# A change to a kernel

A Trainium2 kernel in raw Bass. Each change is traced through the code before it is run; then its result is given, and at the end why.

## The inputs

The reference program's inputs, by name, type and shape:

~~~text
x: float32 [8, 100, 1024]
ctx_2048: float32 [8, 722, 1024]
L0_attn_Wq: float32 [1024, 1024]
L0_attn_Wk: float32 [1024, 1024]
L0_attn_Wv: float32 [1024, 2048]
L0_attn_Wg: float32 [1024, 2048]
L0_attn_Wo: float32 [2048, 1024]
L0_attn_g_norm_weight: float32 [256]
L0_xattn_wq: float32 [1024, 2048]
L0_xattn_wk: float32 [1024, 512]
L0_xattn_wv: float32 [1024, 512]
L0_xattn_wo: float32 [2048, 1024]
L0_xattn_wk_ctx: float32 [1024, 512]
L0_xattn_wv_ctx: float32 [1024, 512]
L0_xattn_q_norm_w: float32 [128]
L0_xattn_k_norm_w: float32 [128]
L0_ffn_w_gate: float32 [4096, 1024]
L0_ffn_w_up: float32 [4096, 1024]
L0_ffn_w_down: float32 [1024, 4096]
~~~

## The kernel

This version passes the check below. Parts that the changes do not touch are left out, as marked.

~~~python
from contextlib import ExitStack
import numpy as np
import concourse.bass as bass
from concourse import mybir
F32 = mybir.dt.float32
F32R = mybir.dt.float32r
ALU = mybir.AluOpType
ACT = mybir.ActivationFunctionType
AX = mybir.AxisListType
ds = bass.ds
P = 128
B, T, D = 8, 100, 1024
# ... lines 13 to 16 left out
QH_N, KV_N, HD = 16, 4, 128
GRP = QH_N // KV_N
CTX = 722
KEYS = CTX + T
# ... lines 21 to 27 left out
RING = 4
KC = -(-KEYS // P)
LASTC = KEYS - (KC - 1) * P
# ... lines 31 to 34 left out
U_V = U_QK + QH_N + KV_N
# ... lines 36 to 62 left out
def unit_matmuls(c, pe, slot, bank, xh, xl, before=None, k_first=False):
# ... lines 64 to 93 left out
def phase_constants(c, nc):
    with nc.Block() as block:
# ... lines 96 to 100 left out
        def _(pool):
# ... lines 102 to 104 left out
            pool.memset(c.ONES_HD[:], 1.0 / HD)
            pool.memset(c.EPS5[:], 1e-5)
            pool.memset(c.EPS6[:], 1e-6)
def phase_context(c, nc):
    with ExitStack() as ctx:
        sb = lambda name, shape, dt=F32: ctx.enter_context(nc.sbuf_tensor(name, shape, dt))
        sem = lambda name: ctx.enter_context(nc.semaphore(name))
# ... lines 112 to 116 left out
        KS = room[:, at:at + 2 * KV_N * CA].rearrange("p (e v t) -> p e v t", e=2, v=KV_N)
# ... lines 118 to 123 left out
        VS = sb("VS", [P, 3, KV_N * HD])
        chunk_in, chunk_hi, chunk_lo = sem("chunk_in"), sem("chunk_hi"), sem("chunk_lo")
        k_raw, k_sq, k_sq_hi, k_sq_lo, k_var, k_ln, k_rs, k_out = (sem(n) for n in (
            "k_raw", "k_sq", "k_sq_hi", "k_sq_lo", "k_var", "k_ln", "k_rs", "k_out"))
        v_raw, v_out, v_stored = sem("v_raw"), sem("v_out"), sem("v_stored")
        k_stored = [sem("k_stored0"), sem("k_stored1")]
# ... lines 130 to 132 left out
        with nc.Block() as block:
# ... lines 134 to 144 left out
            def _(sp):
# ... lines 146 to 150 left out
                def store(b, e):
# ... lines 152 to 157 left out
                    for t in range(3):
                        rows = min(P, w - t * P)
                        dst = c.vscr[ds(b, 1), :, 0:rows, 3 * e + t, :]
                        sp.dma_start(dst.rearrange("a v p d -> p (a v) d"),
                                     VS[0:rows, t, :].rearrange("p (v d) -> p v d", v=KV_N)
# ... lines 163 to 188 left out
            def _(act):
# ... lines 190 to 196 left out
                def body(b, last):
                    for e in range(2):
                        w, n0 = width[e], 4 * e
                        for h in range(KV_N):
# ... lines 201 to 212 left out
                        for h in range(KV_N):
# ... lines 214 to 217 left out
                act.preload_act_table_set("natural_log_exp_and_others")
# ... lines 219 to 293 left out
            def _(pe):
# ... lines 295 to 325 left out
                with pe.Fori(0, B) as b:
                    for e in range(2):
                        pe.wait_ge(chunk_lo, 2 * b + (e + 2))
                        for h in range(KV_N):
# ... lines 330 to 337 left out
def phase_retention(c, nc):
    with ExitStack() as ctx:
        sb = lambda name, shape, dt=F32: ctx.enter_context(nc.sbuf_tensor(name, shape, dt))
        sem = lambda name: ctx.enter_context(nc.semaphore(name))
# ... lines 342 to 357 left out
        (x_hi, x_lo, turned, roped, qk_hi, qk_lo, v_hi, v_lo, s_raw, s_masked, s_hi, s_lo,
         gated, o_raw, o_sq, o_sq_sum, o_var, o_ln, o_rs, o_gated, o_normed, o_hi, o_lo, wo_raw,
         r_added, r_summed, mean) = (sem("r_" + n) for n in names)
# ... lines 361 to 373 left out
        with nc.Block() as block:
# ... lines 375 to 382 left out
            def _(act):
# ... lines 384 to 389 left out
                def head(i, first):
# ... lines 391 to 413 left out
                    act.preload_act_table_set("natural_log_exp_and_others")
# ... lines 415 to 620 left out
class LayerNorm:
    def __init__(self, c, nc, ctx, name, SQ, Y, Z):
        sem = lambda n: ctx.enter_context(nc.semaphore(name + n))
        self.c, self.SQ, self.Y, self.Z = c, SQ, Y, Z
        (self.centred, self.squared, self.sq_used, self.ln, self.rs, self.newton, self.normed,
         self.hi, self.lo) = (sem(n) for n in (
# ... lines 627 to 643 left out
    def scalar(self, act, split=True):
# ... lines 645 to 654 left out
        act.preload_act_table_set("natural_log_exp_and_others")
# ... lines 656 to 708 left out
def phase_result(c, nc):
    with ExitStack() as ctx:
        sb = lambda n, shape, dt=F32: ctx.enter_context(nc.sbuf_tensor("e_" + n, shape, dt))
        norm = LayerNorm(c, nc, ctx, "e_", sb("SQ", [P, 4, HALF]), sb("Y", [P, NT])[:],
                         sb("Z", [P, NT])[:])
        stored = ctx.enter_context(nc.semaphore("e_stored"))
        with nc.Block() as block:
# ... lines 716 to 728 left out
            def _(sp):
                for h in range(2):
                    for k in range(0, KT, 2):
                        sp.wait_ge(norm.normed, KT * h + k + 2)
                        cols = slice(h * HALF, (h + 1) * HALF)
                        sp.dma_start(c.out[:, k:k + 2, cols],
                                     c.R[:, k:k + 2, cols]).then_inc(stored, 16)
                sp.wait_ge(stored, 16 * KT)
def phase_heads(c, nc):
    HEADS = QH_N + KV_N
    TURNS = HEADS // 4
    with ExitStack() as ctx:
        sb = lambda n, shape, dt=F32: ctx.enter_context(nc.sbuf_tensor("h_" + n, shape, dt))
        sem = lambda n: ctx.enter_context(nc.semaphore("h_" + n))
# ... lines 743 to 746 left out
        squared, sq_hi, sq_lo, taken, var, ln, rs, roped, out = (sem(n) for n in (
# ... lines 748 to 777 left out
                        pe.wait_ge(c.w_lo, 4 * i + (U_QK + j + 1))
                        unit_matmuls(c, pe, j % 2, 2 * (j % 2), c.XH, c.XL,
                                     (lambda h, k: norm.wait_inputs(pe, h, k))
                                     if j == 0 else None)
                        if not (first and j == 0):
                            variance((j - 1) % 4, i if j > 0 else i - 1)
                turn(0, True)
                with pe.Fori(1, TURNS) as i:
                    turn(i, False)
                variance(3, TURNS - 1)
            @block.scalar
            def _(act):
                def root(j, i):
                    act.wait_ge(var, 4 * i + (j + 2))
                    act.wait_ge(out, 4 * i + (j + 1))
                    rsqrt_from(c, act, halves(RS[:, j % 2, :]), banks2(c, 4 + 2 * (j % 2)),
                               c.EPS6[:], ln, 4 * i + (j + 3)).then_inc(rs, 1)
                act.activation(ONE[:], c.ONES_HD[:], ACT.Copy)
                norm.scalar(act)
                def turn(i, first):
                    for j in range(4):
                        split_hi(c, act, U_QK + j + 2, i, 1)
                        act.wait_ge(sq_lo, 4 * i + (j + 1))
                        act.activation(halves(SQ[:]), banks2(c, 2 * (j % 2)),
                                       ACT.Square).then_inc(squared, 1)
                        act.wait_ge(squared, 4 * i + (j + 1))
                        act.wait_ge(var, 4 * i + (j + 1))
                        act.activation(SQH[:], SQ[:], ACT.Copy).then_inc(sq_hi, 1)
                        if not (first and j == 0):
                            root((j - 1) % 4, i if j > 0 else i - 1)
                turn(0, True)
                with act.Fori(1, TURNS) as i:
                    turn(i, False)
                root(3, TURNS - 1)
            @block.vector
            def _(dve):
                def finish(j, i):
                    dve.wait_ge(roped, 4 * i + (j + 1))
                    dve.wait_ge(rs, 4 * i + (j + 1))
                    dve.tensor_tensor(c.QX[:, ds(4 * NT * i + j * NT, NT)], T1[:, j % 2, :],
                                      RS[:, j % 2, :], ALU.mult).then_inc(out, 1)
                norm.vector(dve)
                def turn(i, first):
                    for j in range(4):
                        split_lo(c, dve, U_QK + j + 2, i, 1)
                        dve.wait_ge(squared, 4 * i + (j + 1))
                        for h in range(2):
                            bank = c.PS[:, 2 * (j % 2) + h, 0:HALF].rearrange(
                                "p (b t) -> p b t", t=T)
                            cols = slice(h * HALF, (h + 1) * HALF)
                            t1 = T1[:, j % 2, cols].rearrange("p (b t) -> p b t", t=T)
                            t2 = T2[:, cols].rearrange("p (b t) -> p b t", t=T)
                            dve.scalar_tensor_tensor(
                                out=t1, in0=bank, scalar=c.NW[:, ds(4 * i + j, 1)],
                                in1=c.COS[:].unsqueeze(1).broadcast_to([P, 4, T]), op0=ALU.mult,
                                op1=ALU.mult)
                            for lo in (0, 64):
                                hi = 64 - lo
                                ins = dve.scalar_tensor_tensor(
                                    out=t2[lo:lo + 64], in0=bank[hi:hi + 64],
                                    scalar=c.NW[lo:lo + 64, ds(4 * i + (HEADS + j), 1)],
                                    in1=c.SIN[lo:lo + 64].unsqueeze(1).broadcast_to([64, 4, T]),
                                    op0=ALU.mult, op1=ALU.mult)
                        ins.then_inc(taken, 1)
                        dve.wait_ge(taken, 4 * i + (j + 3))
                        dve.tensor_tensor(T1[:, j % 2, :], T1[:, j % 2, :], T2[:],
                                          ALU.add).then_inc(roped, 1)
                        dve.wait_ge(sq_hi, 4 * i + (j + 1))
                        dve.tensor_tensor(SQL[:], SQ[:], SQH[:].bitcast(F32),
                                          ALU.subtract).then_inc(sq_lo, 1)
                        if first and j == 0:
                            dve.wait_ge(roped, 1)
                        else:
                            finish((j - 1) % 4, i if j > 0 else i - 1)
                            dve.wait_ge(out, 4 * i + (j + 2))
                turn(0, True)
                with dve.Fori(1, TURNS) as i:
                    turn(i, False)
                finish(3, TURNS - 1)
def phase_self_kv(c, nc):
# ... lines 858 to 864 stand in the diff
                for v in range(KV_N):
                    sp.dma_start(c.kscr[:, v, :, CTX:KEYS].rearrange("b p t -> p b t"),
                                 c.QX[:, (QH_N + v) * NT:(QH_N + v + 1) * NT]
                                 .rearrange("p (b t) -> p b t", t=T)).then_inc(stored, 16)
                sp.wait_ge(stored, 16 * KV_N)
                sp.dma_start(c.KRAW[:], c.kscr[0, 0]).then_inc(c.k_in, 16)
                weight_stream(c, sp, U_V // 2 + 2, 1)
                for m in range(2):
                    sp.wait_ge(copied, m + 1)
                    for v in range(2):
                        for lo, hi, chunk, row in ((0, P - SELF_P, SELF_C, SELF_P),
                                                   (P - SELF_P, T, SELF_C + 1, 0)):
                            sp.dma_start(
# ... lines 878 to 884 stand in the diff
                    for s in range(2):
                        pe.wait_ge(c.w_lo, U_V + 2 * m + s + 1)
                        value_matmuls(c, pe, s, 4 * m)
            @block.scalar
            def _(act):
                for j in range(4):
                    split_hi(c, act, U_V + j + 2)
            @block.vector
            def _(dve):
                for m in range(2):
                    split_lo(c, dve, U_V + 2 * m + 2)
                    split_lo(c, dve, U_V + 2 * m + 3)
                    dve.wait_ge(c.unit_done, U_V + 2 * m + 2 - U_RET)
                    dve.tensor_copy(VT[:, m].rearrange("p (g b) n -> p g (b n)", b=2),
                                    c.PS[0:T, 4 * m:4 * m + 4, :]).then_inc(copied, 1)
def phase_attention(c, nc):
    with ExitStack() as ctx:
# ... lines 902 to 908 stand in the diff
            dims = "abc"[:len(shape)]
            views = [x[:].rearrange("p k t -> p (k t)")[:, at[0]:at[0] + n].rearrange(
                f"p ({' '.join(dims)}) -> p {' '.join(dims)}",
                **dict(zip(dims, shape))) for x in (c.XH, c.XL)]
            at[0] += n
            return views
        KHL = room(2, KEYS)
# ... lines 916 to 925 stand in the diff
        (v_in, tables, k_hi, k_lo, v_hi, v_lo, q_hi, q_lo, m_raw, maxed, diag, s_raw,
         exped, e_hi, e_lo, weighed, ln, inverted, newton, o_out, zeroed) = (sem(n) for n in (
             "v_in", "tables", "k_hi", "k_lo", "v_hi", "v_lo", "q_hi", "q_lo", "m_raw",
             "maxed", "diag", "s_raw", "exped", "e_hi", "e_lo", "weighed", "ln", "inverted",
             "newton", "o_out", "zeroed"))
        SCALE = float(HD) ** -0.5
        qx = c.QX[:].rearrange("p (h n) -> p h n", n=NT)
        rows = [P] * (KC - 1) + [LASTC]
        MAXIMA_AT = (1, 2, 4, 5)
        KEYS_AT, VALUES_AT = 0, 4
        OUTPUT_AT = 2
        def query_view(b, v):
            return qx[:, GRP * v:GRP * (v + 1), ds(b * T, T)]
        def heads(ap):
            return ap.rearrange("p (h t) -> p h t", h=GRP)
        def after(b, v, last):
            if v + 1 < KV_N:
                return b, v + 1
            return None if last else (b + 1, 0)
        def before(b, v, first):
            if v > 0:
                return b, v - 1
            return None if first else (b - 1, KV_N - 1)
        def chunk_no(b, v, k):
            return KV_N * KC * b, KC * v + k
        def every_batch(eng, body):
            body(0, True, False)
            with eng.Fori(1, B - 1) as b:
                body(b, False, False)
            body(B - 1, False, True)
# ... lines 956 to 961 stand in the diff
                pool.sem_inc(maxed, 2)
                pool.sem_inc(diag, 2)
                pool.sem_inc(exped, RING)
                pool.sem_inc(e_lo, RING)
                pool.sem_inc(weighed, KC)
                pool.sem_inc(o_out, 1)
                def values_lo(b, v):
                    pool.wait_ge(v_hi, 4 * b + (v + 1))
                    pool.tensor_tensor(VHL[1][:, v % 2, :], VRAW[:].rearrange("p k d -> p (k d)"),
                                       VHL[0][:, v % 2, :].bitcast(F32),
                                       ALU.subtract).then_inc(v_lo, 1)
                def diagonal(b, v, j):
                    pool.wait_ge(maxed, 16 * b + (4 * v + j + 3))
                    pool.tensor_tensor(DG[:, v % 2, j * T:(j + 1) * T], c.ID[0:T, 0:T],
                                       MX[:, j % 2:j % 2 + 1].broadcast_to([T, T]),
                                       ALU.mult).then_inc(diag, 1)
                def body(b, first, last):
                    for v in range(KV_N):
                        if (nxt := after(b, v, last)) is not None:
                            for j in range(GRP):
                                diagonal(*nxt, j)
                            values_lo(*nxt)
                for j in range(GRP):
                    diagonal(0, 0, j)
                values_lo(0, 0)
                every_batch(pool, body)
# ... lines 988 to 993 stand in the diff
                            sp.wait_ge(k_lo, 4 * b + (v + 1))
                            sp.dma_start(KRAW[:], c.kscr[ds(b, 1), v]
                                         .rearrange("a p t -> (a p) t")).then_inc(k_in, 16)
                        sp.wait_ge(v_lo, 4 * b + (v + 1))
                        sp.dma_start(VRAW[:, 0:KC - 1, :], c.vscr[ds(b, 1), v, :, 0:KC - 1, :]
                                     .rearrange("a p k d -> (a p) k d")).then_inc(v_in, 16)
                        sp.dma_start(VRAW[0:LASTC, KC - 1, :],
                                     c.vscr[ds(b, 1), v, 0:LASTC, KC - 1, :]
                                     .rearrange("a p d -> (a p) d")).then_inc(v_in, 16)
                every_batch(sp, body)
            @block.tensor
            def _(pe):
                def maxima_scores(b, v, j):
                    if j == 0:
                        pe.wait_ge(q_hi, 4 * b + (v + 1))
                    pe.wait_ge(maxed, 16 * b + (4 * v + j + 1))
                    q, s = QHL[0][:, v % 2, j * T:(j + 1) * T], 2 * (j % 2)
                    pe.matmul(c.PS[0:T, s, 0:KEY_A], q, KHL[0][:, v % 2, 0:KEY_A], start=True,
                              stop=True)
                    pe.matmul(c.PS[0:T, s + 1, 0:KEY_A], q, KHL[0][:, v % 2, KEYS - KEY_A:KEYS],
                              start=True, stop=False, skip_group_check=True)
                    pe.matmul(c.PS[0:T, s + 1, KEY_A - T:KEY_A], ID4[:, 0:T],
                              MASK[:, SELF_P:SELF_P + T], start=False, stop=True,
                              skip_group_check=True).then_inc(m_raw, 1)
                def scores(b, v, k):
                    n, at = chunk_no(b, v, k)
                    out = c.PS[0:rows[k], 4 + at % 2, 0:GT]
                    kh, kl = (x[:, v % 2, k * P:k * P + rows[k]] for x in KHL)
                    qh, ql = (x[:, v % 2, :] for x in QHL)
                    pe.wait_ge(exped, n + (at + 1 + RING - 2))
                    if k == 0:
                        pe.wait_ge(q_lo, 4 * b + (v + 1))
                    pe.matmul(out, kh, qh, start=True, stop=False)
                    pe.matmul(out, kh, ql, start=False, stop=False)
                    pe.matmul(out, kl, qh, start=False, stop=False)
                    if k >= SELF_C:
                        m0 = (k - SELF_C) * P
                        pe.matmul(out, MASK[:, m0:m0 + rows[k]], ID4[:], start=False, stop=False)
                    if k == 0:
                        pe.wait_ge(diag, 16 * b + (4 * v + 4 + 2))
                    pe.matmul(out, NEG[:, 0:rows[k]], DG[:, v % 2, :], start=False,
                              stop=True).then_inc(s_raw, 1)
                def weigh(b, v, k):
                    n, at = chunk_no(b, v, k)
                    pe.wait_ge(e_lo, n + (at + 1 + RING))
                    if k == 0:
                        pe.wait_ge(v_lo, 4 * b + (v + 2))
                        pe.wait_ge(o_out, 4 * b + (v + 1))
                    r = rows[k]
                    vh, vl = (x[0:r, v % 2, k * HD:(k + 1) * HD] for x in VHL)
                    eh, el = (x[0:r, k, :] for x in EHL)
                    out, total = c.PS[:, 6, 0:GT], c.PS[:, 7, 0:GT]
                    pe.matmul(out, vh, eh, start=(k == 0), stop=False)
                    pe.matmul(out, vh, el, start=False, stop=False)
                    pe.matmul(out, vl, eh, start=False, stop=(k == KC - 1))
                    pe.matmul(total, ONE[0:r, :], eh, start=(k == 0), stop=False)
                    pe.matmul(total, ONE[0:r, :], el, start=False,
                              stop=(k == KC - 1)).then_inc(weighed, 1)
                WEIGHED_OF_LAST = {0: (3, 4), 1: (5,), 2: (6,)}
                WEIGHED_OF_OWN = {5: (0, 1), 6: (2,)}
                def body(b, first, last):
                    for v in range(KV_N):
                        nxt, prev = after(b, v, last), before(b, v, first)
                        for k in range(KC):
                            scores(b, v, k)
                            for w in WEIGHED_OF_LAST.get(k, ()) if prev is not None else ():
                                weigh(*prev, w)
                            for w in WEIGHED_OF_OWN.get(k, ()):
                                weigh(b, v, w)
                            if k in MAXIMA_AT and nxt is not None:
                                maxima_scores(*nxt, MAXIMA_AT.index(k))
                pe.wait_ge(tables, 4)
                for j in range(GRP):
                    maxima_scores(0, 0, j)
                every_batch(pe, body)
                for k in range(3, KC):
                    weigh(B - 1, KV_N - 1, k)
            @block.scalar
            def _(act):
                def keys_hi(b, v):
                    act.wait_ge(k_in, 64 * b + 16 * (v + 1))
                    act.activation(KHL[0][:, v % 2, :], KRAW[:], ACT.Copy).then_inc(k_hi, 1)
                    act.activation(heads(QHL[0][:, v % 2, :]), query_view(b, v),
                                   ACT.Copy).then_inc(q_hi, 1)
                def values_hi(b, v):
                    act.wait_ge(v_in, 128 * b + 32 * (v + 1))
                    act.activation(VHL[0][:, v % 2, :], VRAW[:].rearrange("p k d -> p (k d)"),
                                   ACT.Copy).then_inc(v_hi, 1)
                def exponentials(b, v, k):
                    n, at = chunk_no(b, v, k)
                    r = rows[k]
                    act.wait_ge(s_raw, n + (at + 1))
                    act.wait_ge(e_lo, n + (at + 1))
                    act.activation(E[0:r, at % RING, :], c.PS[0:r, 4 + at % 2, 0:GT], ACT.Exp,
                                   scale=SCALE).then_inc(exped, 1)
                    act.wait_ge(exped, n + (at + 1 + RING))
                    act.wait_ge(weighed, n + (at + 1))
                    act.activation(EHL[0][0:r, k, :], E[0:r, at % RING, :],
                                   ACT.Copy).then_inc(e_hi, 1)
                def inverse(b, v):
                    act.wait_ge(weighed, 28 * b + (KC * v + 2 * KC))
                    act.wait_ge(o_out, 4 * b + (v + 1))
                    act.activation(IV[:], c.PS[:, 7, 0:GT], ACT.Ln).then_inc(ln, 1)
                    act.wait_ge(ln, 4 * b + (v + 1))
                    act.activation(IV[:], IV[:], ACT.Exp, scale=-1.0).then_inc(inverted, 1)
                def body(b, first, last):
                    for v in range(KV_N):
                        nxt, prev = after(b, v, last), before(b, v, first)
                        for k in range(KC):
                            if k == 0 and nxt is not None:
                                keys_hi(*nxt)
                            exponentials(b, v, k)
                            if k == 2 and prev is not None:
# ... lines 1107 to 1113 stand in the diff
                act.activation(NEG[:], c.ONES[0:T, :], ACT.Copy, scale=-1.0).then_inc(tables, 1)
                act.activation(ONE[:], c.ONES[:], ACT.Copy).then_inc(tables, 1)
                keys_hi(0, 0)
                values_hi(0, 0)
                every_batch(act, body)
                inverse(B - 1, KV_N - 1)
            @block.vector
            def _(dve):
                def keys_lo(b, v):
                    dve.wait_ge(k_hi, 4 * b + (v + 1))
                    dve.tensor_tensor(KHL[1][:, v % 2, :], KRAW[:],
                                      KHL[0][:, v % 2, :].bitcast(F32),
                                      ALU.subtract).then_inc(k_lo, 1)
                    dve.wait_ge(q_hi, 4 * b + (v + 1))
                    dve.tensor_tensor(heads(QHL[1][:, v % 2, :]), query_view(b, v),
                                      heads(QHL[0][:, v % 2, :].bitcast(F32)),
                                      ALU.subtract).then_inc(q_lo, 1)
                def maximum(b, v, j):
                    dve.wait_ge(m_raw, 16 * b + (4 * v + j + 1))
                    dve.wait_ge(diag, 16 * b + (4 * v + j + 1))
                    dve.tensor_reduce(MX[:, j % 2:j % 2 + 1], c.PS[0:T, 2 * (j % 2):2 * (j % 2) + 2, 0:KEY_A], AX.XY,
                                      ALU.max).then_inc(maxed, 1)
                def exponentials_lo(b, v, k):
                    n, at = chunk_no(b, v, k)
                    r = rows[k]
                    dve.wait_ge(e_hi, n + (at + 1))
                    dve.tensor_tensor(EHL[1][0:r, k, :], E[0:r, at % RING, :],
                                      EHL[0][0:r, k, :].bitcast(F32),
                                      ALU.subtract).then_inc(e_lo, 1)
                def output(b, v):
                    dve.wait_ge(inverted, 4 * b + (v + 1))
                    dve.tensor_tensor(CV[:], c.PS[:, 7, 0:GT], IV[:], ALU.mult).then_inc(newton, 1)
                    dve.wait_ge(newton, 8 * b + (2 * v + 1))
                    dve.scalar_tensor_tensor(out=CV[:], in0=CV[:], scalar=2.0, in1=IV[:],
                                             op0=ALU.subtract, op1=ALU.mult).then_inc(newton, 1)
                    dve.wait_ge(newton, 8 * b + (2 * v + 2))
                    dve.scalar_tensor_tensor(out=query_view(b, v), in0=heads(c.PS[:, 6, 0:GT]),
                                             scalar=-1.0, in1=heads(CV[:]), op0=ALU.mult,
                                             op1=ALU.mult).then_inc(o_out, 1)
                def body(b, first, last):
                    for v in range(KV_N):
                        nxt, prev = after(b, v, last), before(b, v, first)
                        for k in range(KC):
                            if k in MAXIMA_AT and nxt is not None:
                                maximum(*nxt, MAXIMA_AT.index(k))
                            if k == OUTPUT_AT and prev is not None:
                                output(*prev)
                            exponentials_lo(b, v, k)
                            if k == KEYS_AT and nxt is not None:
                                keys_lo(*nxt)
                keys_lo(0, 0)
                for j in range(GRP):
                    maximum(0, 0, j)
                every_batch(dve, body)
                output(B - 1, KV_N - 1)
def phase_attention_out(c, nc):
    with ExitStack() as ctx:
        sem = lambda n: ctx.enter_context(nc.semaphore("w_" + n))
        x_hi, x_lo, added, summed, mean = (sem(n) for n in (
            "x_hi", "x_lo", "added", "summed", "mean"))
        SUM = ctx.enter_context(nc.sbuf_tensor("w_SUM", [P, NT], F32))
        qx = c.QX[:].rearrange("p (h n) -> p h n", n=NT)
        with nc.Block() as block:
            @block.gpsimd
            def _(pool):
                pool.sem_inc(added, 4)
                pool.memset(SUM[:], 0.0).then_inc(summed, 1)
            @block.sync
            def _(sp):
                weight_stream(c, sp, U_WO // 2 + 2, 4)
            @block.tensor
            def _(pe):
                for g in range(2):
                    with pe.Fori(0, 2) as q:
                        for j in range(4):
                            pe.wait_ge(added, 4 * q + (8 * g + j + 1))
                            pe.wait_ge(c.w_lo, 4 * q + (U_WO + 8 * g + j + 1))
                            unit_matmuls(c, pe, j % 2, 2 * j, c.XH, c.XL,
                                         (lambda h, k: pe.wait_ge(x_lo, 8 * g + k + 1))
                                         if j == 0 else None, k_first=(j == 0))
# ... lines 1194 to 1227 left out
def phase_ffn(c, nc):
    PER = 24
    with ExitStack() as ctx:
        sb = lambda n, shape, dt=F32: ctx.enter_context(nc.sbuf_tensor("f_" + n, shape, dt))
        sem = lambda n: ctx.enter_context(nc.semaphore("f_" + n))
        HH, HL = sb("HH", [P, KT, NT], F32R), sb("HL", [P, KT, NT], F32R)
        G, HF = sb("G", [P, NT]), sb("HF", [P, NT])
        gated, freed, h_hi, h_lo, summed, mean = (sem(n) for n in (
# ... lines 1236 to 1276 left out
                                           ACT.Silu).then_inc(gated, 1)
                            split_ahead_hi(c, act, 2 * e + 1, t, m, 0)
                            act.wait_ge(freed, PER * t + 4 * m + (2 * e + 2 + 4))
                            act.activation(HH[:, 2 * m + e, :], HF[:],
                                           ACT.Copy).then_inc(h_hi, 1)
                    with act.Fori(0, 2) as m:
                        for j in range(4):
                            split_ahead_hi(c, act, j, t, m, 16)
            @block.vector
            def _(dve):
                def turn(t, last):
                    with dve.Fori(0, 4) as m:
                        for e in range(2):
                            split_ahead_lo(c, dve, 2 * e, t, m, 0)
                            split_ahead_lo(c, dve, 2 * e + 1, t, m, 0)
                            dve.wait_ge(gated, 8 * t + 2 * m + (e + 1))
                            dve.wait_ge(c.unit_done,
                                        PER * t + 4 * m + (U_FFN + 2 * e + 2 - U_RET))
                            dve.tensor_tensor(halves(HF[:]), banks2(c, 4 * e + 2),
                                              halves(G[:]), ALU.mult).then_inc(freed, 2)
                            dve.wait_ge(h_hi, 8 * t + 2 * m + (e + 1))
                            dve.tensor_tensor(
                                HL[:, ds(2 * m + e, 1), :].rearrange("p a t -> p (a t)"), HF[:],
                                HH[:, ds(2 * m + e, 1), :].rearrange("p a t -> p (a t)")
                                .bitcast(F32), ALU.subtract).then_inc(h_lo, 1)
                            dve.wait_ge(h_lo, 8 * t + 2 * m + (e + 1))
                    with dve.Fori(0, 2) as m:
                        for j in range(4):
                            split_ahead_lo(c, dve, j, t, m, 16)
                            dve.wait_ge(c.unit_done,
                                        PER * t + 4 * m + (U_FFN + 16 + j + 1 - U_RET))
                            r = c.R[:, ds(4 * m + j, 1), :].rearrange(
                                "p a (h t) -> p (a h) t", h=2)
                            dve.tensor_tensor(r, r, banks2(c, 2 * j),
                                              ALU.add).then_inc(freed, 1)
                            if last:
                                dve.wait_ge(freed, PER * t + 4 * m + (16 + j + 1 + 4))
                                dve.wait_ge(summed, 4 * m + (j + 1))
                                dve.tensor_tensor(
                                    SUM[:], SUM[:], c.R[:, ds(4 * m + j, 1), :]
                                    .rearrange("p a t -> p (a t)"), ALU.add).then_inc(summed, 1)
                norm.vector(dve)
                with dve.Fori(0, CHUNKS - 1) as t:
                    turn(t, False)
                turn(CHUNKS - 1, True)
def split_ahead_hi(c, act, j, t, m, off):
    u = U_FFN + off + j + 2
    act.wait_ge(c.raw[(u // 2) % 2], 96 * t + 16 * m + 16 * (u // 4 + 1))
    act.wait_ge(c.unit_done, 24 * t + 4 * m + (u - U_RET - 1))
    act.activation(c.WH[:, u % 2, :], raw_unit(c, u), ACT.Copy).then_inc(c.w_hi, 1)
def split_ahead_lo(c, dve, j, t, m, off):
    u = U_FFN + off + j + 2
    dve.wait_ge(c.w_hi, 24 * t + 4 * m + (u + 1))
    dve.tensor_tensor(c.WL[:, u % 2, :], raw_unit(c, u), c.WH[:, u % 2, :].bitcast(F32),
                      ALU.subtract).then_inc(c.w_lo, 1)
def decoder_layer(nc, c):
    with ExitStack() as ctx:
        sb = lambda n, shape, dt=F32: ctx.enter_context(nc.sbuf_tensor(n, shape, dt))
        sem = lambda n: ctx.enter_context(nc.semaphore(n))
        c.PS = ctx.enter_context(nc.psum_tensor("PS", [P, 8, 512], F32))
        c.RAW = sb("RAW", [P, 2, 2 * UNIT])
        c.WH, c.WL = sb("WH", [P, 2, UNIT], F32R), sb("WL", [P, 2, UNIT], F32R)
        c.COS, c.SIN = sb("COS", [P, T]), sb("SIN", [P, T])
        c.ID = sb("ID", [P, P])
        c.CMASK = sb("CMASK", [T, SELF_P + T])
        c.NW = sb("NW", [P, 2 * (QH_N + KV_N)])
        c.ONES_D, c.ONES_DV, c.ONES_HD = (sb(n, [P, P]) for n in ("ONES_D", "ONES_DV", "ONES_HD"))
        c.ONES = sb("ONES", [P, P])
        c.EPS5, c.EPS6 = sb("EPS5", [P, 1]), sb("EPS6", [P, 1])
        c.raw = [sem("raw0"), sem("raw1")]
        c.w_hi, c.w_lo, c.unit_done = sem("w_hi"), sem("w_lo"), sem("unit_done")
        c.const_in = sem("const_in")
        c.x_in = [sem(f"x_in{k}") for k in range(KT)]
        c.R = sb("R", [P, KT, NT])
        phase_constants(c, nc)
        phase_context(c, nc)
        c.XH, c.XL = sb("XH", [P, KT, NT], F32R), sb("XL", [P, KT, NT], F32R)
        phase_retention(c, nc)
        with ExitStack() as attention:
            c.QX = attention.enter_context(nc.sbuf_tensor("QX", [P, (QH_N + KV_N) * NT], F32))
# ... lines 1357 to 1362 stand in the diff
        phase_ffn(c, nc)
        phase_result(c, nc)
def _tables():
    inv = np.float32(1.0) / np.float32(10000.0) ** (np.arange(0, HD, 2, dtype=np.float32)
                                                    / np.float32(HD))
    angle = np.arange(T, dtype=np.float32)[:, None] * inv[None, :]
    cos, sin = np.cos(angle).T, np.sin(angle).T
    gamma = np.float32(1.0) - np.exp2(-5.0 - np.arange(RH, dtype=np.float32)).astype(np.float32)
    diff = np.arange(T)[None, :] - np.arange(T)[:, None]
    power = np.exp2(np.log2(gamma.astype(np.float64))[None, :, None]
                    * np.maximum(diff, 0)[:, None, :])
    decay = np.where(diff[:, None, :] >= 0, power * float(HD) ** -0.5, 0.0)
    future = np.arange(T)[None, :] > np.arange(T)[:, None]
    f = lambda a: np.ascontiguousarray(a, dtype=np.float32)
    return {"cos": f(np.concatenate([cos, cos])), "sin": f(np.concatenate([-sin, sin])),
            "decay": f(decay), "cmask": f(np.pad(np.where(future, -1e30, 0.0), ((0, 0), (SELF_P, 0)))), "ident": f(np.eye(P))}
def _unit(w, n0):
    return w[:, n0:n0 + P].reshape(KT, P, P).transpose(1, 0, 2).reshape(P, UNIT)
def _values(w, n0, n):
    return w[:, n0:n0 + n].reshape(KT, P, n).transpose(1, 0, 2).reshape(P, KT * n)
def _pack_weights(a):
    out = np.empty((PAIRS, P, 2 * UNIT), np.float32)
    at = [0]
    def put(*parts):
        for x in parts:
            for m in range(0, x.shape[1], UNIT):
                out[at[0] // 2, :, (at[0] % 2) * UNIT:(at[0] % 2 + 1) * UNIT] = x[:, m:m + UNIT]
                at[0] += 1
    put(*(_unit(a["L0_xattn_wk_ctx"], v * HD) for v in range(KV_N)))
    put(_values(a["L0_xattn_wv_ctx"], 0, KV_N * HD))
    for h in range(RH + 1):
        if h < RH:
            put(_unit(a["L0_attn_Wq"], h * P), _unit(a["L0_attn_Wk"], h * P))
        if h > 0:
            put(a["L0_attn_Wo"][(h - 1) * RDV:h * RDV].reshape(2, P, KT, P).transpose(1, 2, 0, 3)
                .reshape(P, 2 * UNIT))
        if h < RH:
            put(_values(a["L0_attn_Wv"], h * RDV, RDV))
            put(_unit(a["L0_attn_Wg"], h * RDV), _unit(a["L0_attn_Wg"], h * RDV + P))
    put(*(_unit(a["L0_xattn_wq"], h * HD) for h in range(QH_N)))
    put(*(_unit(a["L0_xattn_wk"], v * HD) for v in range(KV_N)))
    put(*(_values(a["L0_xattn_wv"], m * 2 * HD, 2 * HD) for m in range(2)))
    for g in range(2):
        put(*(_unit(a["L0_xattn_wo"][g * D:(g + 1) * D], n * P) for n in range(KT)))
    gate, up, down = (a[f"L0_ffn_w_{n}"].T for n in ("gate", "up", "down"))
    for t in range(CHUNKS):
        for k in range(KT):
            put(_unit(gate, t * D + k * P), _unit(up, t * D + k * P))
        put(*(_unit(down[t * D:(t + 1) * D], n * P) for n in range(KT)))
    return out
def kernel(**inputs):
    import concourse.bacc as bacc
    from concourse.bass_utils import run_bass_kernel_spmd
    a = {k: np.asarray(v) for k, v in inputs.items()}
    qw, kw = a["L0_xattn_q_norm_w"], a["L0_xattn_k_norm_w"]
    turn = lambda w: np.concatenate([w[HD // 2:], w[:HD // 2]])
    arrays = {
        "weights": _pack_weights(a),
        "x": np.ascontiguousarray(a["x"].reshape(NT, KT, P).transpose(2, 1, 0)),
        "context": np.ascontiguousarray(
            a["ctx_2048"].reshape(B, CTX, KT, P).transpose(0, 3, 2, 1)),
        "gnw": np.ascontiguousarray(a["L0_attn_g_norm_weight"].reshape(2, P).T),
        "nw": np.stack([qw] * QH_N + [kw] * KV_N + [turn(qw)] * QH_N + [turn(kw)] * KV_N, 1),
        **_tables(),
    }
    nc = bacc.Bacc("TRN2", target_bir_lowering=False, num_devices=1)
    c = Core()
    for name, array in arrays.items():
        handle = nc.dram_tensor(name + "_dram", array.shape, F32, kind="ExternalInput")
        c.__dict__[name] = handle.ap()
    c.out = nc.dram_tensor("out_dram", (P, KT, NT), F32, kind="ExternalOutput").ap()
    c.kscr = nc.dram_tensor("keys_scratch", (B, KV_N, P, KEYS), F32, kind="Internal").ap()
    c.vscr = nc.dram_tensor("values_scratch", (B, KV_N, P, KC, HD), F32, kind="Internal").ap()
    decoder_layer(nc, c)
    r = run_bass_kernel_spmd(nc, [{k + "_dram": v for k, v in arrays.items()}], core_ids=[0])
    return r.results[0]["out_dram"].transpose(2, 1, 0).reshape(B, T, D)
~~~

## The check

Each version is built for the chip and then run in the instruction-level simulator with its race detector on. The run must end, and the outputs must be finite and agree with the reference within bounds. A version can fail by a data race, a semaphore race, a deadlock, NaN or inf, wrong values, a read of memory that it has not written, or a refusal by the build. The simulator fills memory that was never written with NaN and refuses most reads of bytes that still belong to an earlier tile.

## Change 1, to the kernel above

~~~diff
--- before.py
+++ after.py
@@ -858,7 +858,7 @@
     with ExitStack() as ctx:
         sem = lambda n: ctx.enter_context(nc.semaphore("s_" + n))
         VT = ctx.enter_context(nc.sbuf_tensor("VT", [T, 2, B, 2 * HD], F32))
-        copied, stored = sem("copied"), sem("stored")
+        copied, stored = sem("copied"), c.kv_stored
         with nc.Block() as block:
             @block.sync
             def _(sp):
@@ -878,7 +878,6 @@
                                 c.vscr[:, 2 * m + v, row:row + hi - lo, chunk, :]
                                 .rearrange("b p d -> p b d"),
                                 VT[lo:hi, m, :, v * HD:(v + 1) * HD]).then_inc(stored, 16)
-                sp.wait_ge(stored, 16 * (KV_N + 8))
             @block.tensor
             def _(pe):
                 for m in range(2):
@@ -902,7 +901,8 @@
         sb = lambda n, shape, dt=F32: ctx.enter_context(nc.sbuf_tensor("a_" + n, shape, dt))
         sem = lambda n: ctx.enter_context(nc.semaphore("a_" + n))
         GT = GRP * T
-        KRAW, VRAW = c.KRAW, sb("VRAW", [P, KC, HD])
+        KRAW, VRAW, E = c.KRAW, sb("VRAW", [P, KC, HD]), sb("E", [P, RING, GT])
+        IV, CV, DG = sb("IV", [P, GT]), sb("CV", [P, GT]), sb("DG", [T, 2, GT], F32R)
         at = [0]
         def room(*shape):
             n = int(np.prod(shape))
@@ -916,10 +916,7 @@
         VHL = room(2, KC * HD)
         EHL = room(KC, GT)
         QHL = [sb("QH", [P, 2, GT], F32R), sb("QL", [P, 2, GT], F32R)]
-        E = sb("E", [P, RING, GT])
         MX = sb("MX", [T, 2])
-        DG = sb("DG", [T, 2, GT], F32R)
-        IV, CV = sb("IV", [P, GT]), sb("CV", [P, GT])
         MASK, ID4 = sb("MASK", [T, SELF_P + T], F32R), sb("ID4", [T, GT], F32R)
         NEG, ONE = sb("NEG", [T, P], F32R), sb("ONE", [P, P], F32R)
         k_in = c.k_in
@@ -956,6 +953,7 @@
         with nc.Block() as block:
             @block.gpsimd
             def _(pool):
+                pool.wait_ge(c.kv_stored, 16 * (KV_N + 8))
                 pool.memset(VRAW[:, KC - 1, :], 0.0).then_inc(zeroed, 1)
                 pool.sem_inc(k_lo, 1)
                 pool.sem_inc(v_lo, 1)
@@ -988,6 +986,7 @@
             @block.sync
             def _(sp):
                 sp.wait_ge(zeroed, 1)
+                sp.wait_ge(c.kv_stored, 16 * (KV_N + 8))
                 def body(b, first, last):
                     for v in range(KV_N):
                         if not (first and v == 0):
@@ -1107,7 +1106,6 @@
                                 inverse(*prev)
                             if k == VALUES_AT and nxt is not None:
                                 values_hi(*nxt)
-                act.preload_act_table_set("natural_log_exp_and_others")
                 act.activation(MASK[:], c.CMASK[:], ACT.Copy).then_inc(tables, 1)
                 act.activation(heads(ID4[:]), c.ID[0:T, 0:T].unsqueeze(1)
                                .broadcast_to([T, GRP, T]), ACT.Copy).then_inc(tables, 1)
@@ -1357,6 +1355,7 @@
             phase_heads(c, nc)
             c.KRAW = attention.enter_context(nc.sbuf_tensor("a_KRAW", [P, KEYS], F32))
             c.k_in = attention.enter_context(nc.semaphore("a_k_in"))
+            c.kv_stored = attention.enter_context(nc.semaphore("kv_stored"))
             phase_self_kv(c, nc)
             phase_attention(c, nc)
             phase_attention_out(c, nc)
~~~

### Trace

1. The hunks, in order.
- H1: `stored` in `phase_self_kv` becomes `c.kv_stored`, a semaphore that outlives the phase.
- H2: the final `sp.wait_ge(stored, 16 * (KV_N + 8))` goes; it covered the eight DMAs that read `VT` and write `c.vscr`.
- H3, H4: `VRAW, E, IV, CV, DG` are allocated first, ahead of `QH, QL, MX, MASK, ID4, NEG, ONE`. Shapes are unchanged.
- H5: Pool waits `c.kv_stored >= 192` before the memset of `VRAW[:, 6, :]`.
- H6: SP waits the same after `zeroed`.
- H7: the table preload at the head of the attention ScalarE stream goes.
- H8: `kv_stored` is allocated in the `attention` scope, after `a_k_in`.

2. Counts on `kv_stored`. Four key stores give 4 × 16 = 64, and `sp.wait_ge(stored, 16 * KV_N)` stands before any value store is issued, so 64 means those four. The value stores are m (2) × v (2) × 2 pieces = 8 DMAs, 128 more. The total is 192 = `16 * (KV_N + 8)`. Can 192 be met with a store unfinished? It is the sum of all increments, and the Trainium skill (DMA: Bandwidth & Descriptors) states that a DMA's full 16 means its data has landed. Both new waits cover all twelve DMAs, and the semaphore stays allocated through `phase_attention`.

3. What H2 leaves in flight. SP now ends the block after issuing the last stores; those with m = 1 are issued only after `copied >= 2`, at the end of the phase. They read `VT[lo:hi, 1, :, ...]`. `VT` is released when the `ExitStack` closes. Its row is 2 × 8 × 256 × 4 = 16384 bytes, with m = 0 at bytes 0 to 8191 and m = 1 at 8192 to 16383. What the exit of `nc.Block()` does about DMAs in flight is not printed, and the Trainium skill does not say; every printed phase closes its stores with an explicit wait. The question: which attention tensors take these 16384 bytes, and is each first write ordered after 192?

4. Sizes per partition, GT = 400, KC = 7, LASTC = 54:
- VRAW 7 × 128 × 4 = 3584, offsets 0 to 3583
- E 4 × 400 × 4 = 6400, 3584 to 9983
- IV 1600, 9984 to 11583
- CV 1600, 11584 to 13183
- DG 2 × 400 × 4 = 3200, 13184 to 16383

The sum is 3584 + 6400 + 1600 + 1600 + 3200 = 16384, the size of `VT` exactly. Every size is a multiple of 64. `KRAW` is allocated before both phases, so `VT` and `VRAW` are each the first allocation after it; with allocation in order from the freed address, QH starts at 16384, past `VT`. The allocator's code is not printed. The set of tensors is the same, so the total does not grow.

5. VRAW. The Pool memset stands directly behind the Pool wait for 192. SP's loads stand behind `zeroed` and its own wait for 192, plus `v_lo >= 4b + v + 1`: for (0,0) 1, met by Pool's `sem_inc(v_lo, 1)`, which also follows the wait. The loads read `c.vscr`, whose self rows the eight stores write; SP's wait orders that read. Both accesses are covered.

6. DG. `diagonal(0, 0, 0)` writes `DG[:, 0, 0:100]`, offsets 13184 upward, inside `VT[:, 1]`. It is a Pool instruction behind the Pool wait and behind `maxed >= 3`. Later ones, (b, v, j) up to (7, 3, 3) with `maxed >= 112 + 12 + 3 + 3 = 130 = 2 + 128`, follow on the same stream. No DG write precedes 192.

7. E. ScalarE has no wait on `kv_stored`, so the chain must be indirect. `exponentials(0, 0, 0)` waits `s_raw >= 1` and `e_lo >= 1`. `e_lo` first moves by `pool.sem_inc(e_lo, RING)`, after the Pool wait; DVE's increments need `e_hi`, which follows this same write. `s_raw` needs `scores(0,0,0)`, which waits `diag >= 6`: Pool's 2 plus four diagonals. Also, `values_hi(0, 0)` precedes it on ScalarE and waits `v_in >= 32`, loads issued behind SP's wait for 192. Three chains lead back to the stores.

8. IV and CV. `inverse(0, 0)` waits `weighed >= 14`: Pool's 7 plus seven `weigh` calls. `output(0, 0)` writes CV after `inverted >= 1`. Both lie downstream of step 7.

9. Writes that run before 192. ScalarE writes MASK, ID4, NEG, ONE, then `keys_hi(0, 0)` after `k_in >= 16`: `KHL[0][:, 0]` in `c.XH` and `QH`. DVE's `keys_lo(0, 0)` writes `KHL[1]` in `c.XL` and `QL`. Does any land on `VT`? By step 4 QH, QL, MASK, ID4, NEG, ONE start at 16384 or later; in the old order QH at 3584 would have. XH and XL are engine-read in `phase_self_kv`, not by the stores. PE's `maxima_scores(0,0,0)` waits `maxed >= 1`, again a Pool increment after the wait; MX is written after `m_raw`. None meets the stores.

10. Deadlock? The stores are issued in the earlier block and need nothing from attention. Pool then releases `zeroed` and the seeds. First trip: `k_lo` is 1 from Pool, then 2 after `keys_lo(0,0)`. Can DVE's increment arrive before Pool's seed? Yes, since DVE needs only `k_hi`. SP's wait `k_lo >= 2` for (0,1) needs both, and SP's first wait is that one, since (0,0) is skipped. The lowest waits on the other seeded semaphores have engine increments only downstream of Pool, as steps 5 to 9 trace. The seeds were ordered the same way against DVE before; only their timing shifts. The `KRAW` reload for (0,1) reads `c.kscr`, complete at 64.

11. H7. The removed line has no semaphore. Its neighbours are Copy activations, then Exp and Ln. The Trainium skill (ScalarE: Activation LUTs) warns that a function missing from the active set gives wrong values silently, that Copy is in every set, and that a compiler pass normally places loads. Which set is active? `phase_heads` runs `norm.scalar(act)`, which preloads `natural_log_exp_and_others`, the set holding both Exp and Ln; afterwards the printed ScalarE lines use Square, Copy, `rsqrt_from` and `split_hi`, whose bodies are left out. No printed line loads another set before attention, so the needed set stays active.

12. Weighing. No fault was found. The riskiest new access is ScalarE's first write of E over bytes the m = 1 stores read, closed by `act.wait_ge(e_lo, ...)` and `act.wait_ge(v_in, ...)` behind the two waits for 192. The remaining risks are unprinted: an allocation that shifts QH onto `VT` (a race), and the treatment of stores left open across the block's end. The exact 16384-byte cover and the closed chains point to a pass.

Verdict before the run: it passes the check (chance of passing: 80 in 100).

### Result

The version passed the check.

## Why change 1 passed

A near version failed with a data race:

~~~text
RaceCondition: Single-core race (core 0)
WRITE(a_VRAW) without proper synchronization with prior op READ(VT) that updates kv_stored to 80, but this WRITE only waited on kv_stored >= 64. The prior op is SDMA packets on HWDGE queue of SP (qSPDynamicHW) engines 0,1 (#150 on engine 0).
Prior Instruction I-4040 :  SP DMACopy wait:S[s_copied]>=1 out=[dt.float32@values_scratch_set+74112:[[896, 46], [458752, 8], [1, 128]]] in=[dt.float32@VT_set:[[4096, 46], [256, 8], [1, 128]]] queue=qSPDynamicHW mode=Copy oob_is_err=True cce_op=AluOpType.bypass single_packet=False ant_dge_precooked=True  update:S[kv_stored]+=16
[cut]
~~~

From that version to this one:

~~~diff
--- before.py
+++ after.py
@@ -902,5 +902,6 @@
         sem = lambda n: ctx.enter_context(nc.semaphore("a_" + n))
         GT = GRP * T
-        KRAW, VRAW = c.KRAW, sb("VRAW", [P, KC, HD])
+        KRAW, VRAW, E = c.KRAW, sb("VRAW", [P, KC, HD]), sb("E", [P, RING, GT])
+        IV, CV, DG = sb("IV", [P, GT]), sb("CV", [P, GT]), sb("DG", [T, 2, GT], F32R)
         at = [0]
         def room(*shape):
@@ -916,8 +917,5 @@
         EHL = room(KC, GT)
         QHL = [sb("QH", [P, 2, GT], F32R), sb("QL", [P, 2, GT], F32R)]
-        E = sb("E", [P, RING, GT])
         MX = sb("MX", [T, 2])
-        DG = sb("DG", [T, 2, GT], F32R)
-        IV, CV = sb("IV", [P, GT]), sb("CV", [P, GT])
         MASK, ID4 = sb("MASK", [T, SELF_P + T], F32R), sb("ID4", [T, GT], F32R)
         NEG, ONE = sb("NEG", [T, P], F32R), sb("ONE", [P, P], F32R)
@@ -956,4 +954,5 @@
             @block.gpsimd
             def _(pool):
+                pool.wait_ge(c.kv_stored, 16 * (KV_N + 8))
                 pool.memset(VRAW[:, KC - 1, :], 0.0).then_inc(zeroed, 1)
                 pool.sem_inc(k_lo, 1)
~~~

With `sp.wait_ge(stored, 16 * (KV_N + 8))` gone, eight DMAs may still be reading `VT` when `phase_attention` takes its bytes. The rule, from the Trainium skill (DMA: Bandwidth & Descriptors): a DMA is done only at its full increment, so every first write into those bytes must follow 64 + 128 = 192. The passing kernel had that wait at the end of `phase_self_kv`.

The message shows the reuse: `WRITE(a_VRAW)` against `READ(VT)` by I-4040, the first value store, which takes `kv_stored` to 80, while the write had waited only for 64. SP's loads into `VRAW` stand behind its wait for 192 in that version too, since the diff does not touch that line, so the write is the Pool memset, whose `VRAW[:, KC - 1, :]` covers bytes 3072 to 3583, inside `VT[:, 0]`. The added `pool.wait_ge(c.kv_stored, 16 * (KV_N + 8))` closes it.

The reordering closes the next place. VRAW, E, IV, CV and DG sum to 3584 + 6400 + 1600 + 1600 + 3200 = 16384 bytes, the row of `VT`, and each first write follows that Pool wait or SP's. `QH`, written by `keys_hi(0, 0)` after `k_in` alone, moves past `VT`; in the old order it would start at 3584 and race (not run, the message names only `a_VRAW`).

The trace in hindsight. The forecast was right. Steps 4 and 5 decided it: the 16384-byte cover and the memset behind the wait for 192. Step 12 is false in one point: the first write of E goes to slot `at % RING` = 0, bytes 3584 to 5183, which the m = 0 stores read and not the m = 1 stores; the waits it names cover that write all the same. Step 4 rested on the unprinted allocator; the message confirms that `a_VRAW` overlaps `VT`, and the pass indicates that `QH` lies clear of it. The doubt of step 3 is settled by the message for these stores: the end of the block does not cover SP's stores in flight. Step 11 rested on the left-out bodies of `rsqrt_from` and `split_hi`; the active table set on a chip is not run.

To carry over. When the closing wait on a phase's store DMAs moves into the next phase, add up in bytes which new SBUF tensors take the freed source tensor's place. Then trace the first write of each, memsets included, back to the full semaphore count.
